# A change to a kernel

A Trainium2 kernel in raw Bass. Each change is traced through the code before it is run; then its result is given, and at the end why.

## The inputs

From the reference program:

~~~python
kernel_name = 'mk_adj_preln_d4_adj_r2_c59c73'
~~~

The reference program's inputs, by name, type and shape:

~~~text
x: float32 [64, 128, 128]
adj: int32 [64, 128, 128]
nodemask: float32 [64, 128]
L0_gnn_W: float32 [128, 128]
L0_gnn_b: float32 [128]
L0_gnn_a: float32 [256]
L1_gnn_W1: float32 [128, 128]
L1_gnn_b1: float32 [128]
L1_gnn_W2: float32 [128, 128]
L1_gnn_b2: float32 [128]
L1_gnn_Wu: float32 [128, 256]
L1_gnn_bu: float32 [128]
L2_gnn_W: float32 [128, 128]
L2_gnn_a_w: float32 [8, 256]
L2_gnn_a_b: float32 [8]
L3_gnn_W1: float32 [64, 128]
L3_gnn_b1: float32 [64]
L3_gnn_g1: float32 [64]
L3_gnn_be1: float32 [64]
L3_gnn_W2: float32 [1, 64]
L3_gnn_b2: float32 [1]
L3_gnn_Wg: float32 [128, 128]
L3_gnn_bg: float32 [128]
L3_gnn_gg: float32 [128]
L3_gnn_beg: float32 [128]
L3_gnn_Wt: float32 [128, 256]
L3_gnn_bt: float32 [128]
~~~

## The kernel

This version passes the check below. Parts that the changes do not touch are left out, as marked.

~~~python
from contextlib import ExitStack
import numpy as np
import concourse.bass as bass
from concourse import mybir
ALU = mybir.AluOpType
ACT = mybir.ActivationFunctionType
F32 = mybir.dt.float32
BF16 = mybir.dt.bfloat16
I32 = mybir.dt.int32
AX = mybir.AxisListType
B, N, C = 64, 128, 128
G = 4
QUADS = B // G
QC = G * N
EPS = 1e-5
# ... lines 16 to 25 stand in the diff
MAXED = (0, 2)
def done(n):
    return n + 1 + BIAS
def constants():
    bf = mybir.dt.np(BF16)
# ... lines 31 to 37 stand in the diff
    dmask = np.ones((N, HID), np.float32)
    dmask[N // 2:, HID - 1] = 0.0
    quarter, row = np.divmod(np.arange(N), 32)
    linrows = np.where(np.isin(row, (0, 2)), np.where(quarter < 2, 0.01, 1.0), 0.0).astype(np.float32).reshape(N, 1)
    slab, half, step, node = np.meshgrid(MAXED, range(2), range(8), range(N), indexing="ij")
    other = (node + 1 + 8 * slab + 32 * half + step) % N
    ends = (np.arange(N)[:, None] == node.reshape(1, -1)) * 1.0 + (np.arange(N)[:, None] == other.reshape(1, -1))
    return {
        "c_linrows": linrows,
        "c_ends": ends.astype(bf),
        "c_ident": np.eye(N, dtype=np.float32),
# ... lines 49 to 55 stand in the diff
class Parts:
    pass
def build(nc, a, out):
    with ExitStack() as ctx:
        k = Parts()
        k.a = a
        k.sb = lambda c, name, shape, dt: c.enter_context(nc.sbuf_tensor(name, shape, dt))
        k.ps = lambda c, name, shape, dt=F32: c.enter_context(nc.psum_tensor(name, shape, dt))
        k.sem = lambda name: ctx.enter_context(nc.semaphore(name))
        sb = lambda name, shape, dt=F32: k.sb(ctx, name, shape, dt)
        k.x = sb("x_all", [N, B * C])
        k.negm = sb("negm", [N, B * N], BF16)
        k.ident = sb("ident", [N, N])
# ... lines 69 to 73 left out
        k.centered, k.normed = k.sem("centered"), k.sem("normed")
        k.norm_sems = [k.sem(f"norm_{n}") for n in ("halves", "parts", "eps_added", "rooted")]
# ... lines 76 to 83 left out
        k.b2 = sb("l1_b2", [C, 1])
        k.wuT = sb("l1_wuT", [C, 2, C])
        k.bu = sb("l1_bu_bc", [N, C])
# ... lines 87 to 101 left out
def phase_load(nc, k, a):
    with ExitStack() as ctx:
# ... lines 104 to 113 left out
        loaded, turned, copied, folded, spread = (k.sem(n) for n in (
# ... lines 115 to 118 left out
        masked = k.sem("masked")
        x_in = [k.sem(f"x_in{i}") for i in range(DEPTH)]
        adj_in = [k.sem(f"adj_in{i}") for i in range(DEPTH)]
        turns = [
            (a["L0_gnn_W"], N, w0T[:, :]), (a["L1_gnn_W1"], N, k.w1T[:, :]), (a["L1_gnn_W2"], N, k.w2T[:, :]),
            (a["L1_gnn_Wu"][:, 0:C], N, k.wuT[:, 0, :]), (a["L1_gnn_Wu"][:, C:2 * C], N, k.wuT[:, 1, :]),
# ... lines 125 to 130 left out
        row = lambda v, n: v.rearrange("(o c) -> o c", o=1).broadcast_to([n, v.shape[0]])
        with nc.Block() as block:
            @block.sync
            def _(sp):
# ... lines 135 to 137 left out
                load(k.ident[:, :], a["c_ident"])
                load(k.identb[:, :], a["c_identb"])
                for i, (src, rows, _) in enumerate(turns):
                    load(raw[0:rows, i, :], src)
# ... lines 142 to 149 left out
                load(k.b2[:, :], col(a["L1_gnn_b2"], C))
                load(k.ab[:, :], col(a["L2_gnn_a_b"], HEADS))
                load(k.b0[:, :], row(a["L0_gnn_b"], N))
                load(k.bu[:, :], row(a["L1_gnn_bu"], N))
                load(k.bt[:, :], row(a["L3_gnn_bt"], N))
                for half in (0, HID):
                    rows = slice(half, half + HID)
                    load(k.pcol[rows, 0:1], col(a["L3_gnn_b1"], HID))
                    load(k.pcol[rows, 1:2], col(a["L3_gnn_g1"], HID))
# ... lines 159 to 176 left out
            def _(pe):
# ... lines 178 to 184 left out
                nc.tensor.transpose(ps[:, 3, N:N + B], nmraw[:, :], k.ident[0:B, 0:B]).then_inc(turned, 1)
# ... lines 186 to 190 left out
            def _(dve):
# ... lines 192 to 198 left out
                EARLY = QUADS - 4
# ... lines 200 to 215 left out
                nc.vector.tensor_reduce(k.c0[:, :], ps[:, 6, 0:2], AX.X, ALU.add).then_inc(spread, 1)
# ... lines 217 to 224 left out
def phase_norm(nc, k, layer):
    with ExitStack() as ctx:
        sb = lambda name: k.sb(ctx, f"n{layer}_{name}", [N, B], F32)
# ... lines 228 to 230 left out
        with nc.Block() as block:
            @block.vector
            def _(dve):
                mean = (k.stats[:, :, 1], k.stats[:, :, 4])
                summed = (k.stats[:, :, 2], k.stats[:, :, 5])
                nc.vector.tensor_tensor(msum[:, :], mean[0], mean[1], ALU.add)
                nc.vector.tensor_tensor(mdif[:, :], mean[0], mean[1], ALU.subtract)
                nc.vector.tensor_tensor(squares[:, :], summed[0], summed[1], ALU.add).then_inc(halves, 1)
# ... lines 239 to 243 left out
                nc.vector.scalar_tensor_tensor(out=ve[:, :], in0=apart[:, :], scalar=0.25, in1=within[:, :],
                                               op0=ALU.mult, op1=ALU.add).then_inc(eps_added, 1)
# ... lines 246 to 257 left out
def normalize(nc, k, pool, xn, layer, g):
    nc.gpsimd.tensor_tensor(quad_rows(xn), quad_rows(k.x[:, bass.ds(g * QC, QC)]), per_row(k.nmean, g),
                            ALU.add).then_inc(k.centered, 1)
    pool.wait_ge(k.centered, normalized(layer, g))
    nc.gpsimd.tensor_tensor(quad_rows(xn), quad_rows(xn), per_row(k.rstd, g), ALU.mult).then_inc(k.normed, 1)
def phase_gat(nc, k):
    phase_norm(nc, k, 0)
    with ExitStack() as ctx:
        sb = lambda name, shape, dt=F32: k.sb(ctx, "g_" + name, shape, dt)
        xn = sb("xn", [N, 2, QC])
        hT = sb("hT", [C, 2, QC])
# ... lines 269 to 277 left out
        sem = lambda name: k.sem("g_" + name)
        transposed, relued, h_mm, h_ready, e_mm, e_copied, leaky, negmax, expd = (sem(n) for n in (
            "transposed", "relued", "h_mm", "h_ready", "e_mm", "e_copied", "leaky", "negmax", "expd"))
        ex_turned, exT_ready, recip, scaled, out_mm, added = (sem(n) for n in (
# ... lines 282 to 293 left out
        with nc.Block() as block:
# ... lines 295 to 305 left out
            def _(pe):
                for s in (transposed, h_mm, e_mm, ex_turned, out_mm):
                    pe.sem_inc(s, BIAS)
                def turn(g, p):
                    pe.wait_ge(k.normed, normalized(0, g))
                    pe.wait_ge(relued, done(g - 1))
                    for i in range(G):
                        last = nc.tensor.transpose(psT[:, b(i)], xn[:, p, b(i)], k.ident[:, :])
                    last.then_inc(transposed, 1)
                def slot(g, p, exists):
                    q = 1 - p
                    if exists(4):
# ... lines 318 to 320 left out
                        pe.wait_ge(added, done(m - 1))
# ... lines 322 to 325 left out
                    if exists(3):
# ... lines 327 to 329 left out
                        for i in range(G):
                            last = nc.tensor.transpose(psD[:, b(i)], ex[:, q, b(i)], k.ident[:, :])
                        last.then_inc(ex_turned, 1)
                    if exists(0):
                        pe.wait_ge(relued, done(g))
                        pe.wait_ge(h_ready, done(g - 1))
                        for i in range(G):
                            last = nc.tensor.matmul(psH[:, b(i)], hT[:, p, b(i)], k.w0[:, :], start=True, stop=True)
                        last.then_inc(h_mm, 1)
                        pe.wait_ge(e_copied, done(g - 1))
                        nc.tensor.matmul(psE[:, :], k.wdst[:, :], hT[:, p, :], start=True, stop=False)
                        nc.tensor.matmul(psE[:, :], k.identb[:, :], k.negm[:, bass.ds(g * QC, QC)], start=False, stop=False)
                        for i in range(G):
                            last = nc.tensor.matmul(psE[:, b(i)], hT[:, p, b(i)], k.wsrc[:, :], start=False, stop=i == G - 1)
                        last.then_inc(e_mm, 1)
                    if exists(-1):
                        turn(g + 1, q)
                turn(0, 0)
                slots(pe, slot)
            @block.scalar
            def _(act):
                for s in (relued, e_copied, expd):
                    act.sem_inc(s, BIAS)
                def relu(g, p):
                    act.wait_ge(transposed, done(g))
                    act.wait_ge(e_mm, done(g - 2))
                    nc.scalar.activation(hT[:, p, :], psT[:, :], ACT.Relu).then_inc(relued, 1)
                def slot(g, p, exists):
                    if exists(2):
# ... lines 359 to 362 left out
                        for i in range(G):
                            last = nc.scalar.activation(ex[:, p, b(i)], el[:, p, b(i)], ACT.Exp, bias=nmx[:, p, i:i + 1],
                                                        accum_out=zs[:, p, i:i + 1])
                        last.then_inc(expd, 1)
                    if exists(0):
                        act.wait_ge(e_mm, done(g))
                        act.wait_ge(expd, done(g - 2))
                        nc.scalar.activation(el[:, p, :], psE[:, :], ACT.Identity, bias=k.c0[:, 0:1]).then_inc(e_copied, 1)
                    if exists(-1):
                        relu(g + 1, 1 - p)
                relu(0, 0)
                slots(act, slot)
            @block.vector
            def _(dve):
                for s in (h_ready, leaky, negmax, exT_ready, recip, scaled, added):
                    dve.sem_inc(s, BIAS)
                def slot(g, p, exists):
                    q = 1 - p
                    if exists(3):
# ... lines 382 to 386 left out
                        dve.wait_ge(added, done(m - 2))
                        nc.vector.tensor_tensor(rzm[:, q, :], rz[:, q, :], k.nmT[:, bass.ds(m * G, G)], ALU.mult).then_inc(scaled, 1)
                    if exists(1):
# ... lines 390 to 395 left out
                        nc.vector.tensor_reduce(nmx[:, q, :], el[:, q, :].rearrange("n (b c) -> n b c", c=N), AX.X, ALU.max,
                                                negate=True).then_inc(negmax, 1)
                    if exists(4):
# ... lines 399 to 401 left out
                        for i in range(G):
                            xs = k.x[:, bass.ds((m * G + i) * C, C)]
                            last = nc.vector.scalar_tensor_tensor(out=xs, in0=psO[:, b(i)], scalar=rzm[:, p, i:i + 1], in1=xs,
                                                                  op0=ALU.mult, op1=ALU.add)
                        last.then_inc(added, 1)
# ... lines 407 to 411 left out
                    if exists(4):
                        m = g - 4
                        dve.wait_ge(added, done(m))
                        ln_stats(nc, k, m)
                    if exists(0):
                        dve.wait_ge(h_mm, done(g))
                        nc.vector.tensor_tensor(
                            hs[:, bass.ds(g * QC, QC)].rearrange("n (b c) -> n b c", c=C),
                            psH[:, :].rearrange("n (b c) -> n b c", c=C),
                            k.b0[:, :].unsqueeze(1).broadcast_to([N, G, C]), ALU.add).then_inc(h_ready, 1)
                slots(dve, slot)
def phase_maxpass(nc, k):
# ... lines 424 to 443 stand in the diff
        consts, padded, transposed, relued, m2_mm, m2_copied, m1_mm, m1_copied = (sem(n) for n in (
# ... lines 445 to 454 stand in the diff
                for u in (0, 1):
                    quad(2 * t + (u + 1), 1 - u, True, True)
            quad(QUADS - 1, 1, True, False)
        with nc.Block() as block:
            @block.sync
            def _(sp):
                sp.dma_start(sel[:, :], k.a["c_sel"]).then_inc(consts, 16)
                sp.dma_start(nhot[:, :], k.a["c_nhot"]).then_inc(consts, 16)
                sp.wait_ge(consts, 32)
            @block.gpsimd
            def _(pool):
                def step(g, p):
                    pool.wait_ge(transposed, done(g - 2))
                    normalize(nc, k, pool, xn[:, p, :], 1, g)
                with pool.Fori(0, QUADS // 2) as t:
                    for u in (0, 1):
                        step(2 * t + u, u)
            @block.tensor
            def _(pe):
# ... lines 474 to 479 stand in the diff
                    for i in range(G):
                        last = nc.tensor.transpose(psF[:, b(i)], xn[:, p, b(i)], k.ident[:, :])
                    last.then_inc(transposed, 1)
                def second(g, p):
                    pe.wait_ge(relued, done(g))
                    nc.tensor.matmul(psF[:, :], k.w2T[:, :], hT[:, p, :], start=True, stop=True).then_inc(m2_mm, 1)
                def first(g, p):
                    pe.wait_ge(m2_copied, done(g))
# ... lines 488 to 503 stand in the diff
                def select(g, i, r):
                    n = (g * G + i) * NG + r
# ... lines 506 to 524 stand in the diff
                        if at + 1 < ITEMS:
                            prepare(g, *divmod(at + 1, NG))
# ... lines 527 to 539 stand in the diff
                first(0, 0)
                prepare(0, 0, 0)
                quads(pe, quad)
                update(QUADS - 1, 1)
            @block.scalar
            def _(act):
                for s in (relued, m2_copied, m1_copied, tT_ready, onehot_ready, mT_ready):
                    act.sem_inc(s, BIAS)
                act.wait_ge(consts, 32)
                def relu(g, p):
                    act.wait_ge(transposed, done(g))
                    act.wait_ge(u_mm, done(g - 2))
                    nc.scalar.activation(hT[:, p, :], psF[:, :], ACT.Relu).then_inc(relued, 1)
# ... lines 553 to 568 stand in the diff
                    nc.scalar.activation(flat(tableT), psTT[:, 0:w], ACT.Copy).then_inc(tT_ready, 1)
                    act.wait_ge(match_mm, done(n))
                    nc.scalar.activation(flat(onehot), psC[:, 0:w], ACT.Relu, bias=nhot[:, 0:1]).then_inc(onehot_ready, 1)
# ... lines 572 to 588 stand in the diff
                first(0, 0)
                quads(act, quad)
# ... lines 591 to 671 stand in the diff
                statistics(QUADS - 1)
def phase_heads(nc, k):
    phase_norm(nc, k, 2)
    with ExitStack() as ctx:
        sb = lambda name, shape, dt=F32: k.sb(ctx, "a_" + name, shape, dt)
        HC = HEADS * N
        ROWS = 3 * HEADS
        KR = ROWS + 3
        S2 = 32
        SR = S2 + HEADS
        xn = sb("xn", [N, 2, QC])
        hT = sb("hT", [C, QC])
# ... lines 684 to 697 left out
        bounced = k.sem("a_bounced")
        psF, psA, psO = (k.ps(ctx, "a_" + n, [N, QC]) for n in ("psF", "psA", "psO"))
        psE = k.ps(ctx, "a_psE", [N, 2, HC])
        sem = lambda name: k.sem("a_" + name)
        grounded, consts, cleared, transposed, relued, h_mm, h_ready, s_mm, s_split = (sem(n) for n in (
            "grounded", "consts", "cleared", "transposed", "relued", "h_mm", "h_ready", "s_mm", "s_split"))
        placed, e_mm, e_copied, leaky, negmax, expd = (sem(n) for n in (
            "placed", "e_mm", "e_copied", "leaky", "negmax", "expd"))
        recip, scaled, att_mm, att_ready, out_mm, added = (sem(n) for n in (
            "recip", "scaled", "att_mm", "att_ready", "out_mm", "added"))
# ... lines 708 to 720 left out
        with nc.Block() as block:
            @block.sync
            def _(sp):
# ... lines 724 to 727 left out
                for g in range(QUADS):
                    p = g % 2
                    sp.wait_ge(s_split, done(4 * g + 3))
                    for half, first in ((0, 0), (1, S2)):
                        sp.dma_start(bounce[p, half].rearrange("t h c -> h t c"), parts[first:first + HEADS, p, :, :]).then_inc(bounced, 16)
# ... lines 733 to 747 left out
            def _(pe):
# ... lines 749 to 752 left out
                def turn(g, p):
                    pe.wait_ge(k.normed, normalized(2, g))
                    pe.wait_ge(h_ready, done(g - 1))
                    for i in range(G):
                        last = nc.tensor.transpose(psF[:, b(i)], xn[:, p, b(i)], k.ident[:, :])
                    last.then_inc(transposed, 1)
                def node_scores(g):
                    pe.wait_ge(relued, done(g))
                    nc.tensor.matmul(psF[0:SR, :], wa[:, :], hT[:, :], start=True, stop=True).then_inc(s_mm, 1)
                def hidden(g):
                    pe.wait_ge(s_split, done(4 * g + 1))
                    for i in range(G):
                        last = nc.tensor.matmul(psF[:, b(i)], hT[:, b(i)], k.wl2[:, :], start=True, stop=True)
                    last.then_inc(h_mm, 1)
                def slot(g, p, i, behind, ahead):
                    n = g * G + i
                    if behind(0):
                        pe.wait_ge(placed, 32 * g + 32)
                        pe.wait_ge(leaky, done(n - 2))
                        for half in (0, 1):
                            at = psE[:, i % 2, half * 512:(half + 1) * 512]
# ... lines 774 to 779 left out
                    if behind(4):
                        pe.wait_ge(att_ready, done(n - 4))
                        if i == 0:
                            pe.wait_ge(added, done(g - 2))
# ... lines 784 to 803 left out
            def _(act):
                for s in (relued, h_ready, e_copied, expd):
                    act.sem_inc(s, BIAS)
                def relu(g):
                    act.wait_ge(transposed, done(g))
                    act.wait_ge(h_mm, done(g - 1))
                    nc.scalar.activation(hT[:, :], psF[:, :], ACT.Relu).then_inc(relued, 1)
                def hidden(g, p):
                    act.wait_ge(h_mm, done(g))
                    act.wait_ge(out_mm, done(G * g - (G + 1)))
                    nc.scalar.activation(hs[:, p, :], psF[:, :], ACT.Copy).then_inc(h_ready, 1)
                def slot(g, p, i, behind, ahead):
                    n = g * G + i
                    if behind(2):
# ... lines 818 to 821 left out
                        for h in range(HEADS):
                            last = nc.scalar.activation(ex[:, i % 2, b(h)], eu[:, i % 2, b(h)], ACT.Exp,
                                                        bias=nmx[:, i % 2, h:h + 1], accum_out=zs[:, i % 2, h:h + 1])
                        last.then_inc(expd, 1)
                    if behind(0):
                        act.wait_ge(e_mm, done(n))
                        act.wait_ge(expd, done(n - 2))
                        nc.scalar.activation(eu[:, i % 2, :], psE[:, i % 2, :], ACT.Relu, scale=0.99).then_inc(e_copied, 1)
# ... lines 830 to 837 left out
            def _(dve):
# ... lines 839 to 848 left out
                def split_scores(g, p, placed_before=True):
# ... lines 850 to 852 left out
                    nc.vector.tensor_scalar(parts[:, p, 0, :], psF[0:SR, :], ab[:, 0:1], None, ALU.add).then_inc(s_split, 1)
                    dve.wait_ge(s_split, done(4 * g))
                    nc.vector.scalar_tensor_tensor(out=rest[:, :], in0=psF[0:SR, :], scalar=ab[:, 0:1], in1=parts[:, p, 0, :],
                                                   op0=ALU.add, op1=ALU.subtract).then_inc(s_split, 1)
# ... lines 857 to 860 left out
                def finish(g):
                    dve.wait_ge(out_mm, done(g * G + (G - 1)))
                    xs = k.x[:, bass.ds(g * QC, QC)]
                    nc.vector.tensor_tensor(xs, psO[:, :], xs, ALU.add).then_inc(added, 1)
                    dve.wait_ge(added, done(g))
                    ln_stats(nc, k, g)
                def slot(g, p, i, behind, ahead):
# ... lines 868 to 883 left out
                    if behind(1):
                        m = n - 1
                        dve.wait_ge(e_copied, done(m))
                        nc.vector.scalar_tensor_tensor(out=eu[:, odd, :], in0=psE[:, odd, :], scalar=0.01, in1=eu[:, odd, :],
                                                       op0=ALU.mult, op1=ALU.add).then_inc(leaky, 1)
# ... lines 889 to 898 left out
DUP = N + HID
# ... lines 900 to 924 left out
def phase_pair_inputs(nc, k, hd, split, ends, p1T2):
    with ExitStack() as ctx:
        xn = k.sb(ctx, "i_xn", [N, 2, QC], F32)
        hT = k.sb(ctx, "i_hT", [C, 2, QC], F32)
        rest = k.sb(ctx, "i_rest", [N, 2, G * HID], F32)
        psT, psY = k.ps(ctx, "i_psT", [N, QC]), k.ps(ctx, "i_psY", [N, 2, QC])
        sem = lambda name: k.sem("i_" + name)
        consts, transposed, relued, copied, y_mm, high_ready, rest_ready, mid_ready, low_ready = (sem(n) for n in (
            "consts", "transposed", "relued", "copied", "y_mm", "high_ready", "rest_ready", "mid_ready", "low_ready"))
        b = lambda i: slice(i * N, (i + 1) * N)
        part = lambda g, t: split[:, bass.ds(g * (G * 3 * HID), G * 3 * HID)].rearrange("n (b t o) -> n b t o", b=G, t=3)[:, :, t, :]
        rows = lambda v: v.rearrange("n (b o) -> n b o", o=HID)
# ... lines 937 to 940 left out
        with nc.Block() as block:
# ... lines 942 to 969 left out
            def _(act):
                for s in (relued, high_ready):
                    act.sem_inc(s, BIAS)
                def step(g, p):
# ... lines 974 to 976 left out
                    nc.scalar.activation(hT[:, p, :], psT[:, :], ACT.Relu).then_inc(relued, 1)
                    act.wait_ge(y_mm, done(g))
                    nc.scalar.activation(part(g, 0), rows(psY[:, p, 0:G * HID]), ACT.Copy, scale=-1.0).then_inc(high_ready, 1)
                quads(act, step)
            @block.vector
            def _(dve):
# ... lines 983 to 985 left out
                def step(g, p):
# ... lines 987 to 996 left out
                    nc.vector.tensor_copy(part(g, 1), rows(rest[:, p, :])).then_inc(mid_ready, 1)
                    dve.wait_ge(mid_ready, done(g))
                    nc.vector.tensor_tensor(part(g, 2), rows(rest[:, p, :]), part(g, 1), ALU.subtract).then_inc(low_ready, 1)
                quads(dve, step)
def windows(hd, n, s):
    one = hd[:, bass.ds(n * DUP, N)]
    far = hd[:, bass.ds(n * DUP + (1 + DS * s), N)]
    part = list(one.ap)[0]
    return (bass.AP(one.tensor, one.offset, [part, [0, 2], [0, DS], [1, N]]),
            bass.AP(far.tensor, far.offset, [part, [HID // 2, 2], [1, DS], [1, N]]))
def phase_pair_hidden(nc, k, hd, split, ends, p1T2, hidden, alpha, beta, diag0):
    with ExitStack() as ctx:
        sb = lambda name, shape, dt=F32: k.sb(ctx, "v_" + name, shape, dt)
# ... lines 1010 to 1022 left out
        psS = k.ps(ctx, "v_psS", [N, 512])
        sem = lambda name: k.sem("v_" + name)
        cleared, consts, sub_done, vabs_done, aabs_done, max_done, w_mm, evacuated, squared, totals, folded, algebra, rooted, own_mm = (sem(n) for n in (
            "cleared", "consts", "sub_done", "vabs_done", "aabs_done", "max_done", "w_mm", "evacuated", "squared", "totals", "folded", "algebra", "rooted", "own_mm"))
        weighed = sem("weighed")
        stored = [sem(f"stored{s}") for s in range(SLABS)]
# ... lines 1029 to 1035 left out
        with nc.Block() as block:
# ... lines 1037 to 1055 left out
            def _(dve):
# ... lines 1057 to 1061 left out
                def step(n, buf0):
                    def larger(s):
                        one, far = windows(hd, n, s)
                        dve.wait_ge(w_mm, done((n - 1) * SLABS + s))
                        nc.vector.tensor_tensor(slab(s), one, far, ALU.max).then_inc(max_done, 1)
                    def subtract(s):
                        one, far = windows(hd, n, s)
                        dve.wait_ge(w_mm, done((n - 1) * SLABS + s))
                        nc.vector.tensor_tensor(slab(s), one, far, ALU.subtract).then_inc(sub_done, 1)
# ... lines 1071 to 1080 left out
                nc.vector.tensor_reduce(tot[:, 1:2], hsq[:, :], AX.X, ALU.add).then_inc(totals, 1)
# ... lines 1082 to 1087 left out
                b1, g1, be1, w2, b2 = (k.pcol[:, i:i + 1] for i in range(5))
# ... lines 1089 to 1131 left out
            def _(pe):
# ... lines 1133 to 1167 left out
                nc.tensor.matmul(psS[:, 4:5], spread[0:HID, :], ones[0:HID, 0:1], start=True, stop=True).then_inc(own_mm, 1)
def phase_pair_scores(nc, k, hd, hy, hidden, alpha, beta, diag0, scratch, ystats):
    with ExitStack() as ctx:
        sb = lambda name, shape, dt=F32: k.sb(ctx, "s_" + name, shape, dt)
# ... lines 1172 to 1180 left out
        rows = sb("rows", [N, 512])
# ... lines 1182 to 1194 left out
        sem = lambda name: k.sem("s_" + name)
        consts, cleared, set_up, unfolded, prefilled, arelu_done, vrelu_done, affine_done, leaky_done, p0_mm, p1_mm = (sem(n) for n in (
            "consts", "cleared", "set_up", "unfolded", "prefilled", "arelu_done", "vrelu_done", "affine_done", "leaky_done", "p0_mm", "p1_mm"))
        rows_ready, turned, rot_ready, fwd_ready, m_mm, negmax, expd = (sem(n) for n in (
            "rows_ready", "turned", "rot_ready", "fwd_ready", "m_mm", "negmax", "expd"))
        recip, dg_ready, att_mm, att_ready, hg_mm, hg_ready, y_mm, y_ready, counted = (sem(n) for n in (
            "recip", "dg_ready", "att_mm", "att_ready", "hg_mm", "hg_ready", "y_mm", "y_ready", "counted"))
        hx_ready = sem("hx_ready")
        loaded = [sem(f"loaded{i}") for i in range(4)]
        written = [sem("written0"), sem("written1")]
        back = [sem("back0"), sem("back1")]
# ... lines 1206 to 1217 left out
        with nc.Block() as block:
# ... lines 1219 to 1259 left out
            def _(dve):
# ... lines 1261 to 1278 left out
                nc.vector.scalar_tensor_tensor(out=rowbias[:, :], in0=psA[:, 1:2], scalar=linrows[:, 0:1], in1=k.pcol[:, 4:5],
                                               op0=ALU.mult, op1=ALU.add).then_inc(set_up, 1)
# ... lines 1281 to 1285 left out
                def step(n, p, t, zero, one, two, three, four, five, six, seven):
# ... lines 1287 to 1301 left out
                    if six:
# ... lines 1303 to 1308 left out
                        nc.vector.tensor_scalar(dg[:, p, :], k.ident[:, :], rz[:, p:p + 1], None, ALU.mult).then_inc(dg_ready, 1)
                    if five:
# ... lines 1311 to 1313 left out
                        nc.vector.tensor_reduce(nmx[:, q:q + 1], psM[:, 0:N], AX.X, ALU.max, negate=True).then_inc(negmax, 1)
# ... lines 1315 to 1327 left out
                    if four:
# ... lines 1329 to 1331 left out
                        nc.vector.tensor_tensor(fwd[:, p, :], wide[:, p, 0:N], wide[:, p, N:2 * N], ALU.add).then_inc(fwd_ready, 1)
                graphs(dve, step)
            @block.scalar
            def _(act):
# ... lines 1336 to 1342 left out
                def step(n, p, t, zero, one, two, three, four, five, six, seven):
# ... lines 1344 to 1349 left out
                    if one:
# ... lines 1351 to 1353 left out
                        nc.scalar.activation(rows[:, :], psR[:, q, :], ACT.Identity, bias=rowbias[:, 0:1]).then_inc(rows_ready, 1)
# ... lines 1355 to 1357 left out
                    if seven:
                        m = n - 7
                        act.wait_ge(y_mm, done(m))
                        nc.scalar.activation(hy[:, bass.ds(m * C, C)], psA[:, 128:256], ACT.Identity,
                                             bias=k.pcol[:, 5:6]).then_inc(y_ready, 1)
# ... lines 1363 to 1376 left out
            def _(pe):
# ... lines 1378 to 1393 left out
                def second(m, p):
                    pe.wait_ge(leaky_done, done(2 * m + 1))
                    for q in range(4):
                        last = nc.tensor.matmul(psR[32 * q:32 * q + 32, p, :], place[:, 1, :],
                                                hid[:, 2 + q // 2, (q % 2) * 512:(q % 2) * 512 + 512], start=False, stop=True)
                    last.then_inc(p1_mm, 1)
# ... lines 1400 to 1435 left out
def phase_output(nc, k, hd, hy, ystats, out):
    with ExitStack() as ctx:
        sb = lambda name, shape, dt=F32: k.sb(ctx, "o_" + name, shape, dt)
# ... lines 1439 to 1444 left out
        psU = k.ps(ctx, "o_psU", [N, 2, 512])
        sem = lambda name: k.sem("o_" + name)
        algebra, rooted, scaled, leaky, h_copied, u_mm, biased, res_ready = (sem(n) for n in (
            "algebra", "rooted", "scaled", "leaky", "h_copied", "u_mm", "biased", "res_ready"))
        stored = [sem("stored0"), sem("stored1")]
# ... lines 1450 to 1454 left out
        with nc.Block() as block:
            @block.vector
            def _(dve):
# ... lines 1458 to 1473 left out
                def relu(g, p):
                    dve.wait_ge(scaled, done(g))
                    nc.vector.scalar_tensor_tensor(out=yn[:, p, :], in0=yn[:, p, :], scalar=0.01, in1=yn[:, p, :],
                                                   op0=ALU.mult, op1=ALU.max).then_inc(leaky, 1)
                def step(g, p, t, next=True):
                    if next:
                        relu(g + 1, 1 - p)
                    dve.wait_ge(u_mm, done(g))
                    dve.wait_ge(res_ready, done(g - 2))
                    nc.vector.tensor_tensor(
                        t1[:, p, :].rearrange("n (b c) -> n b c", c=C), psU[:, p, :].rearrange("n (b c) -> n b c", c=C),
                        k.bt[:, :].unsqueeze(1).broadcast_to([N, G, C]), ALU.add).then_inc(biased, 1)
                    dve.wait_ge(biased, done(g))
                    dve.wait_ge(stored[p], 16 * t + 16)
                    nc.vector.tensor_tensor(res[:, p, :], t1[:, p, :], k.x[:, bass.ds(g * QC, QC)], ALU.add).then_inc(res_ready, 1)
# ... lines 1489 to 1495 left out
            def _(pool):
                pool.sem_inc(h_copied, BIAS)
                def step(g, p, t):
                    pool.wait_ge(u_mm, done(g - 2))
# ... lines 1500 to 1504 left out
            def _(act):
# ... lines 1506 to 1509 left out
                def step(g, p, t):
                    act.wait_ge(u_mm, done(g - 2))
# ... lines 1512 to 1515 left out
            def _(pe):
                pe.sem_inc(u_mm, BIAS)
                def step(g, p, t):
                    pe.wait_ge(h_copied, done(g))
                    pe.wait_ge(leaky, done(g))
                    pe.wait_ge(biased, done(g - 2))
# ... lines 1522 to 1524 left out
                    last.then_inc(u_mm, 1)
# ... lines 1526 to 1555 left out
~~~

## The check

Each version is built for the chip and then run in the instruction-level simulator with its race detector on. The run must end, and the outputs must be finite and agree with the reference within bounds. A version can fail by a data race, a semaphore race, a deadlock, NaN or inf, wrong values, a read of memory that it has not written, or a refusal by the build. The simulator fills memory that was never written with NaN and refuses most reads of bytes that still belong to an earlier tile. The race detector takes semaphore waits and drains, with what follows from them, as order. Queue order serves between TensorE's matmuls and transposes, except in the row-tile case below; on another engine it does not order a compute instruction's write after an earlier compute instruction's read, whatever the distance. It also counts as data races, when nothing orders them, two engines on one PSUM bank and 32-partition quadrant, reads included; two matmuls from different row tiles of one tiling mode into one bank and quadrant; and two Pool instructions in which different Q7 cores both read or both write the same 16 partitions, the cores being counted from each operand's start partition. A wait on an engine's compute instruction covers its earlier compute instructions. Most reads of SBUF or PSUM bytes last written under another tensor's name are refused, padding included.

## Change 1, to the kernel above

~~~diff
--- before.py
+++ after.py
@@ -16,10 +16,10 @@
 BIG = float(2.0 ** 60)
 LOWEST = -3.0e38
 HEADS = 8
-BLK = 6
-NBLK = (N + BLK - 1) // BLK
+BLK = 5
+NBLK = 28
 SUB = 2 ** BLK
-NCH = NBLK // 2
+NCH = NBLK // 4
 NG = (NCH + 3) // 4
 HID = C // 2
 BIAS = 12
@@ -31,7 +31,7 @@
     subset = np.arange(SUB)
     sel = np.zeros((N, NBLK * SUB), np.float32)
     for j in range(N):
-        blk, t = divmod(j, BLK)
+        t, blk = divmod(j, NBLK)
         sel[j, blk * SUB:(blk + 1) * SUB] = 2.0 * ((subset >> t) & 1) - 1.0
     nhot = 1.0 - sum((subset >> t) & 1 for t in range(BLK))
     blockind = np.tile(np.repeat(np.eye(HEADS), QC, axis=1), (3, 1))
@@ -49,7 +49,7 @@
         "c_identb": np.eye(N, dtype=np.float32).astype(bf),
         "c_sel": sel.astype(bf),
         "c_blockind": blockind.astype(bf),
-        "c_nhot": np.tile(nhot, 2).astype(np.float32).reshape(N, 1),
+        "c_nhot": np.tile(nhot, 4).astype(np.float32).reshape(N, 1),
         "c_dmask": dmask,
         "c_fold": np.tile(np.eye(HID, dtype=np.float32), (2, 2)),
     }
@@ -424,20 +424,20 @@
     phase_norm(nc, k, 1)
     with ExitStack() as ctx:
         sb = lambda name, shape, dt=F32: k.sb(ctx, "m_" + name, shape, dt)
-        PADN = NBLK * BLK
         xn = sb("xn", [N, 2, QC])
         hT = sb("hT", [C, 2, QC])
         m1 = sb("m1", [C, 2, QC])
-        m2 = sb("m2", [C, 2, G, PADN])
+        m2 = sb("m2", [C, 2, QC])
         table = sb("table", [C, G, NBLK, SUB])
         tableT = sb("tableT", [N, 2, 4, C])
         onehot = sb("onehot", [N, 2, 4, N])
-        part = sb("part", [C, G, NG, N])
+        part = sb("part", [C, 2, NG, N])
         mx = sb("mx", [C, QC])
+        both = sb("both", [C, QC])
         mT = sb("mT", [C, 2, QC])
-        upd = sb("upd", [N, QC])
         sel = sb("sel", [N, NCH * 128], BF16)
         nhot = sb("nhot", [N, 1])
+        one = sb("one", [1, N])
         psF, psTT, psC, psU = (k.ps(ctx, "m_" + n, [N, QC]) for n in ("psF", "psTT", "psC", "psU"))
         psS = k.ps(ctx, "m_psS", [N, 4, 512])
         sem = lambda name: k.sem("m_" + name)
@@ -445,10 +445,11 @@
             "consts", "padded", "transposed", "relued", "m2_mm", "m2_copied", "m1_mm", "m1_copied"))
         grown, tabled, t_turned, tT_ready, match_mm, onehot_ready = (sem(n) for n in (
             "grown", "tabled", "t_turned", "tT_ready", "match_mm", "onehot_ready"))
-        selected, reduced, merged, summed, mT_ready, u_mm, biased, added = (sem(n) for n in (
-            "selected", "reduced", "merged", "summed", "mT_ready", "u_mm", "biased", "added"))
+        selected, reduced, merged, summed, mT_ready, u_mm, added = (sem(n) for n in (
+            "selected", "reduced", "merged", "summed", "mT_ready", "u_mm", "added"))
         b = lambda i: slice(i * N, (i + 1) * N)
         ITEMS = G * NG
+        chunks = lambda r: range(4 * r, min(4 * r + 4, NCH))
         def quads(eng, quad):
             quad(0, 0, False, True)
             with eng.Fori(0, QUADS // 2 - 1) as t:
@@ -474,6 +475,7 @@
                 for s in (transposed, m2_mm, m1_mm, t_turned, match_mm, selected, u_mm):
                     pe.sem_inc(s, BIAS)
                 pe.wait_ge(consts, 32)
+                pe.wait_ge(padded, 1)
                 def turn(g, p):
                     pe.wait_ge(k.normed, normalized(1, g))
                     pe.wait_ge(m1_copied, done(g - 1))
@@ -488,16 +490,15 @@
                     nc.tensor.matmul(psF[:, :], k.w1T[:, :], hT[:, p, :], start=True, stop=True).then_inc(m1_mm, 1)
                 def prepare(g, i, r):
                     n = (g * G + i) * NG + r
-                    chunks = range(4 * r, min(4 * r + 4, NCH))
                     if r == 0:
                         pe.wait_ge(tabled, done(g * G + i))
                     pe.wait_ge(tT_ready, done(n - 1))
-                    for c in chunks:
+                    for c in chunks(r):
                         last = nc.tensor.transpose(psTT[:, b(c % 4)],
-                                                   table[:, i, 2 * c:2 * c + 2, :].rearrange("z q s -> z (q s)"), k.ident[:, :])
+                                                   table[:, i, 4 * c:4 * c + 4, :].rearrange("z q s -> z (q s)"), k.ident[:, :])
                     last.then_inc(t_turned, 1)
                     pe.wait_ge(onehot_ready, done(n - 1))
-                    for c in chunks:
+                    for c in chunks(r):
                         last = nc.tensor.matmul(psC[:, b(c % 4)], sel[:, c * 128:(c + 1) * 128],
                                                 k.mask1[:, bass.ds((g * G + i) * N, N)], start=True, stop=True)
                     last.then_inc(match_mm, 1)
@@ -506,19 +507,21 @@
                     par = (i * NG + r) % 2
                     pe.wait_ge(tT_ready, done(n))
                     pe.wait_ge(onehot_ready, done(n))
-                    pe.wait_ge(reduced, done(n - 2))
-                    for c in range(4 * r, min(4 * r + 4, NCH)):
-                        for q in (0, 1):
+                    pe.wait_ge(reduced, done(n - 1))
+                    for c in chunks(r):
+                        for q in range(4):
                             rows = slice(SUB * q, SUB * q + SUB)
-                            last = nc.tensor.matmul(psS[:, 2 * par + q, b(c % 4)], tableT[rows, par, c % 4, :],
+                            last = nc.tensor.matmul(psS[:, q, b(c % 4)], tableT[rows, par, c % 4, :],
                                                     onehot[rows, par, c % 4, :], start=True, stop=True)
                     last.then_inc(selected, 1)
                 def update(g, p):
+                    pe.wait_ge(added, done(g - 1))
+                    nc.tensor.matmul(psU[:, :].rearrange("n (b c) -> n b c", c=C), one[:, :],
+                                     k.bu[0:1, :].unsqueeze(1).broadcast_to([1, G, C]), start=True, stop=False)
                     pe.wait_ge(mT_ready, done(g))
-                    pe.wait_ge(biased, done(g - 1))
                     for i in range(G):
-                        nc.tensor.matmul(psU[:, b(i)], hT[:, p, b(i)], k.wuT[:, 0, :], start=True, stop=False)
-                        last = nc.tensor.matmul(psU[:, b(i)], mT[:, p, b(i)], k.wuT[:, 1, :], start=False, stop=True)
+                        nc.tensor.matmul(psU[:, b(i)], hT[:, p, b(i)], k.wuT[:, 0, :], start=False, stop=False)
+                        last = nc.tensor.matmul(psU[:, b(i)], mT[:, p, b(i)], k.wuT[:, 1, :], start=False, stop=i == G - 1)
                     last.then_inc(u_mm, 1)
                 def quad(g, p, prev, next):
                     for at in range(ITEMS):
@@ -527,13 +530,13 @@
                         elif next:
                             prepare(g + 1, 0, 0)
                         select(g, *divmod(at, NG))
-                        if at == NG - 1 and prev:
+                        if at == 0 and next:
+                            turn(g + 1, 1 - p)
+                        if at == 1 and prev:
                             update(g - 1, 1 - p)
-                        if at == NG - 1 and next:
-                            turn(g + 1, 1 - p)
-                        if at == NG and next:
+                        if at == 2 and next:
                             second(g + 1, 1 - p)
-                        if at == NG + 1 and next:
+                        if at == 3 and next:
                             first(g + 1, 1 - p)
                 turn(0, 0)
                 second(0, 0)
@@ -553,16 +556,14 @@
                 def second(g, p):
                     act.wait_ge(m2_mm, done(g))
                     act.wait_ge(tabled, done(g * G - (G + 1)))
-                    act.wait_ge(padded, 1)
-                    nc.scalar.activation(m2[:, p, :, 0:N], psF[:, :].rearrange("z (b n) -> z b n", n=N), ACT.Identity,
-                                         bias=k.b2[:, 0:1]).then_inc(m2_copied, 1)
+                    nc.scalar.activation(m2[:, p, :], psF[:, :], ACT.Identity, bias=k.b2[:, 0:1]).then_inc(m2_copied, 1)
                 def first(g, p):
                     act.wait_ge(m1_mm, done(g))
                     act.wait_ge(summed, done(g - 2))
                     nc.scalar.activation(m1[:, p, :], psF[:, :], ACT.Identity, bias=k.b1[:, 0:1]).then_inc(m1_copied, 1)
                 def item(g, at):
                     n = g * ITEMS + at
-                    w = min(4, NCH - 4 * (at % NG)) * N
+                    w = len(chunks(at % NG)) * N
                     flat = lambda t: t[:, at % 2, :, :].rearrange("r c n -> r (c n)")[:, 0:w]
                     act.wait_ge(t_turned, done(n))
                     act.wait_ge(selected, done(n - 2))
@@ -572,17 +573,17 @@
                 def update(g, p):
                     act.wait_ge(summed, done(g))
                     act.wait_ge(u_mm, done(g - 2))
-                    nc.scalar.activation(mT[:, p, :], mx[:, :], ACT.Relu).then_inc(mT_ready, 1)
+                    nc.scalar.activation(mT[:, p, :], both[:, :], ACT.Relu).then_inc(mT_ready, 1)
                 def quad(g, p, prev, next):
                     for at in range(ITEMS):
                         item(g, at)
                         if at == 1 and prev:
                             update(g - 1, 1 - p)
-                        if at == NG and next:
+                        if at == 2 and next:
                             relu(g + 1, 1 - p)
-                        if at == NG + 1 and next:
+                        if at == 3 and next:
                             second(g + 1, 1 - p)
-                        if at == NG + 2 and next:
+                        if at == 4 and next:
                             first(g + 1, 1 - p)
                 relu(0, 0)
                 second(0, 0)
@@ -591,81 +592,88 @@
                 update(QUADS - 1, 1)
             @block.vector
             def _(dve):
-                for s in (tabled, reduced, merged, summed, biased, added):
+                for s in (tabled, reduced, merged, summed, added):
                     dve.sem_inc(s, BIAS)
+                nc.vector.memset(one[:, :], 1.0)
                 nc.vector.memset(table[:].rearrange("z b k s -> z (b k s)"), 0.0).then_inc(padded, 1)
                 dve.wait_ge(padded, 1)
-                nc.vector.memset(table[:, :, 0:NBLK, 0], LOWEST)
-                nc.vector.memset(m2[:, :, :, N:PADN].rearrange("z p b j -> z (p b) j"), LOWEST).then_inc(padded, 1)
+                nc.vector.memset(table[:, :, 0:NBLK, 0], LOWEST).then_inc(padded, 1)
                 dve.wait_ge(padded, 2)
                 def tables(g, p, i, steps=range(BLK)):
                     n = g * G + i
                     if steps[0] == 0:
                         dve.wait_ge(m2_copied, done(g))
                         dve.wait_ge(t_turned, done(n * NG - ((G - 1) * NG + 1)))
-                    node = m2[:, p, i, :].rearrange("z (k t) -> z k t", t=BLK)
                     for t in steps:
                         w = 2 ** t
+                        blocks = min(NBLK, N - NBLK * t)
+                        node = m2[:, p, i * N + NBLK * t:i * N + NBLK * t + blocks].unsqueeze(2)
                         if t > 0:
                             dve.wait_ge(grown, n * (BLK - 1) + t)
-                        nc.vector.tensor_tensor(table[:, i, 0:NBLK, w:2 * w], table[:, i, 0:NBLK, 0:w],
-                                                node[:, :, t:t + 1].broadcast_to([C, NBLK, w]),
+                        nc.vector.tensor_tensor(table[:, i, 0:blocks, w:2 * w], table[:, i, 0:blocks, 0:w],
+                                                node.broadcast_to([C, blocks, w]),
                                                 ALU.max).then_inc(grown if t < BLK - 1 else tabled, 1)
                 def reduce(g, at):
                     n = g * ITEMS + at
                     i, r = divmod(at, NG)
-                    w = min(4, NCH - 4 * r) * N
+                    w = len(chunks(r)) * N
                     dve.wait_ge(selected, done(n))
-                    dve.wait_ge(merged, done(g * G + (i - G)))
-                    nc.vector.tensor_reduce(
-                        part[:, i, r, :],
-                        psS[:, 2 * (at % 2):2 * (at % 2) + 2, 0:w].rearrange("z q (c i) -> z i q c", i=N),
-                        AX.XY, ALU.max).then_inc(reduced, 1)
+                    dve.wait_ge(merged, done(g * G + (i - 2)))
+                    nc.vector.tensor_reduce(part[:, i % 2, r, :], psS[:, :, 0:w].rearrange("z q (c i) -> z i q c", i=N),
+                                            AX.XY, ALU.max).then_inc(reduced, 1)
                 def merge(g, i):
                     dve.wait_ge(reduced, done(g * ITEMS + (i * NG + (NG - 1))))
-                    dve.wait_ge(mT_ready, done(g - 1))
-                    nc.vector.tensor_reduce(mx[:, b(i)], part[:, i, :, :].rearrange("z r i -> z i r"), AX.X,
-                                            ALU.max).then_inc(merged, 1)
+                    dve.wait_ge(summed, done(g - 1))
+                    nc.vector.tensor_tensor(mx[:, b(i)], part[:, i % 2, 0, :], part[:, i % 2, 1, :], ALU.max).then_inc(merged, 1)
                 def add_own(g, p):
                     dve.wait_ge(merged, done(g * G + (G - 1)))
-                    nc.vector.tensor_tensor(mx[:, :], mx[:, :], m1[:, p, :], ALU.add).then_inc(summed, 1)
+                    dve.wait_ge(mT_ready, done(g - 1))
+                    nc.vector.tensor_tensor(both[:, :], mx[:, :], m1[:, p, :], ALU.add).then_inc(summed, 1)
                 def update(g):
                     dve.wait_ge(u_mm, done(g))
-                    dve.wait_ge(added, done(g - 1))
-                    nc.vector.tensor_tensor(
-                        upd[:, :].rearrange("n (b c) -> n b c", c=C), psU[:, :].rearrange("n (b c) -> n b c", c=C),
-                        k.bu[:, :].unsqueeze(1).broadcast_to([N, G, C]), ALU.add).then_inc(biased, 1)
-                    dve.wait_ge(biased, done(g))
                     xs = k.x[:, bass.ds(g * QC, QC)]
-                    nc.vector.scalar_tensor_tensor(out=xs, in0=upd[:, :], scalar=0.0, in1=xs, op0=ALU.max,
+                    nc.vector.scalar_tensor_tensor(out=xs, in0=psU[:, :], scalar=0.0, in1=xs, op0=ALU.max,
                                                    op1=ALU.add).then_inc(added, 1)
                 def statistics(g):
                     dve.wait_ge(added, done(g))
                     ln_stats(nc, k, g)
                 EARLY, LATE = range(BLK - 2), range(BLK - 2, BLK)
                 def quad(g, p, prev, next):
-                    def ahead(i, steps):
-                        if next:
-                            tables(g + 1, 1 - p, i, steps)
                     for at in range(ITEMS):
                         reduce(g, at)
-                        if at % NG == NG - 1:
-                            merge(g, at // NG)
                         if at == 0:
                             if prev:
                                 add_own(g - 1, 1 - p)
-                            tables(g, p, G - 1, EARLY)
+                            tables(g, p, 2, LATE)
                         if at == 1:
-                            tables(g, p, G - 1, LATE)
-                        if at == 3 and prev:
-                            update(g - 1)
-                        if at == 4 and prev:
-                            statistics(g - 1)
-                        if at >= 5 and at < 5 + 2 * (G - 1):
-                            i, half = divmod(at - 5, 2)
-                            ahead(i, LATE if half else EARLY)
-                for i in range(G - 1):
+                            merge(g, 0)
+                            tables(g, p, 3, EARLY)
+                        if at == 2:
+                            tables(g, p, 3, LATE)
+                        if at == 3:
+                            merge(g, 1)
+                            if next:
+                                tables(g + 1, 1 - p, 0, EARLY)
+                        if at == 4:
+                            if prev:
+                                update(g - 1)
+                            if next:
+                                tables(g + 1, 1 - p, 0, LATE)
+                        if at == 5:
+                            merge(g, 2)
+                            if next:
+                                tables(g + 1, 1 - p, 1, EARLY)
+                            if prev:
+                                statistics(g - 1)
+                        if at == 6 and next:
+                            tables(g + 1, 1 - p, 1, LATE)
+                        if at == 7:
+                            merge(g, 3)
+                            if next:
+                                tables(g + 1, 1 - p, 2, EARLY)
+                for i in range(2):
                     tables(0, 0, i)
+                tables(0, 0, 2, EARLY)
                 quads(dve, quad)
                 add_own(QUADS - 1, 1)
                 update(QUADS - 1)
~~~

### Trace

1. Hunks in order.
 - Constants: BLK 5, NBLK 28, SUB 32, NCH = 28//4 = 7, NG = (7+3)//4 = 2, so ITEMS = 8.
 - `sel` maps node j to `t, blk = divmod(j, 28)`; `c_nhot` is tiled 4 times.
 - Buffers: `m2` [C,2,512], `part` [C,2,2,N], new `both` and `one`; `upd` is gone.
 - Semaphore `biased` is gone; `padded` gains a PE waiter and loses its ACT waiter.
 - PE: four row tiles in `select`, a bias matmul in `update`, new slots for `turn`, `update`, `second`, `first`.
 - ACT: `second` writes a flat `m2`, `update` reads `both`, slots move.
 - DVE: new table walk, part rotation, merge by `tensor_tensor`, fused update, new schedule.

2. Shapes. `sel` is NBLK*SUB = 896 wide, and NCH*128 = 896. `np.tile(nhot, 4)` is 4*32 = 128 rows. Chunk c holds blocks 4c..4c+3, at row 32q+s. The transposed `table[:, i, 4*c:4*c+4, :]` gives the same rows, so table and one-hot agree. j = 127 gives t = 4, blk = 15, so 16 blocks have five members and 12 have four. `min(NBLK, N - NBLK * t)` gives 28,28,28,28,16, and t = 4 reads nodes 112..127, inside the slice.

3. Could a four-member block select its unfilled entries 16..31? Their bit 4 adds one to the popcount, but no node feeds it; the score is at most popcount-1, and with `nhot` it is at most 0, which Relu makes 0. The entries hold 0.0 from the full memset of `table`, so neither NaN nor a stray value enters. An empty match takes LOWEST, written at index 0 after `dve.wait_ge(padded, 1)`; readers come after `dve.wait_ge(padded, 2)`.

4. `padded`. The first increment covers `memset(one)` ahead of it on DVE, so PE's `wait_ge(padded, 1)` orders its read of `one`. The second increment follows DVE's own wait for the first; each threshold has one meaning. ACT no longer needs it, as `m2` has no padding.

5. `select` and banks. `psS[:, q, ...]` is bank q, and row tile q always goes there: no two row tiles share a bank. Rows start at 0, 32, 64, 96, positions that the Trainium skill lists as legal for row tiles. All four banks are rewritten on each item, so `wait_ge(reduced, done(n - 1))` replaces n-2: reduce n-1 has finished reading before the write. For r = 1, w = 384; columns 0..383 are written by c = 4..6 and only those are read. tableT slot at%2 is rewritten after `selected` done(n-2).

6. Bias matmul. `one[:, :]` is [1,128] and `k.bu[0:1, :]` broadcast is [1,4,128], both fp32 on partition 0; the output is 128 x 512 fp32, one bank. start=True clears the bank and writes all 512 columns; later matmuls with start=False then add, which the Trainium skill's PSUM rules give for set bits. Does a K=1 tile followed by K=128 matmuls collide in psU? The tiles belong to different tiling modes, and the K=128 tile includes row group 0, so they are not two separate row tiles of one mode. The check names only different row tiles of one mode; queue order stands. The only other K=32 writers go to psS. The bank's former reader is DVE's fused update, and `pe.wait_ge(added, done(g - 1))` orders it.

7. Removed `biased`. The waits that went: PE's on psU, now on `added`; DVE's on `upd`, which no longer exists. The fused `scalar_tensor_tensor` takes psU as its one PSUM input and k.x from SBUF, after `u_mm`. max with 0 then add equals the old pair.

8. `part` rotation. reduce(g, i) waits `merged` done(4g+i-2). For i = 0 that is merge(g-1, 2), slot 0, made at at = 5. For i = 1, merge(g-1, 3), at = 7. For i = 2, merge(g, 0), at = 1, before at = 4. For i = 3, merge(g, 1), at = 3, before at = 6. At g = 0 done(-2) = 11, below BIAS 12. merge waits for the second reduce, whose index is 8g+2i+1.

9. `mx` and `both`. merge waits `summed` done(g-1); add_own(g-1) runs at at = 0, merge(g,0) at at = 1. add_own waits `mT_ready` done(g-1) before overwriting `both`. Is m1 ready for add_own? ACT copies it before the items of quad g; tT_ready, selected, reduced and merged carry that order. ACT `first` waits `summed` done(g-2) before reusing the slot.

10. Tables. Order of n: prologue 0, 1, 2 EARLY; then 2 LATE, 3 EARLY, 3 LATE, next 0, 1, 2 EARLY. It is sequential, so `grown` n*4+t counts right: n = 2 LATE waits 11 and 12 for t = 3, 4. Reuse of table slot i waits `t_turned` index 2n-7; for n = 4g+4 that is 8g+1, the former owner's last transpose. `m2` reuse waits `tabled` index 4g-1 for quad g+1, the last table of quad g-1.

11. Does the moved schedule deadlock? Middle quad g:
 - at 0: PE prepares 1, selects 0, turns g+1 (needs `m1_copied` of g, made last quad). DVE reduces 0, does add_own and table 2.
 - at 1: PE prepares 2 (table 1 made last quad), selects 1, update waits `mT_ready`; ACT gives it after item 1, whose inputs precede it on PE.
 - at 2: ACT relu needs `u_mm` g-1, from PE at 1; PE `second` then follows.
 - at 3: PE prepares 4 (table 2, DVE at 0), selects 3, waits `m2_copied`; ACT gives it after item 3. DVE's table for g+1 waits for that same copy.
 - at 5: prepare 6 needs table 3, DVE at 2. At 7: prepare of g+1 needs its table 0, DVE at 4.
 None waits on something behind its own block.

12. First and last trips. g = 0 has prev False; all negative done() values are at or below 12. g = 15 skips the lookahead; add_own(15) waits merged index 63, PE update(15) waits `added` 14, made at at = 4. The epilogue is ordered the same way on the three engines.

13. Space shrinks: `table` goes from 22528 to 14336 bytes; `both` replaces `upd`. The body of `ln_stats` is left out; its call still follows `wait_ge(added, done(g))`.

14. No fault has been found. The riskiest new access is the K=1 bias matmul sharing psU with K=128 accumulation; the start=True over the whole bank and the `added` wait close it. Next is the single-buffered psS, closed by `reduced` done(n - 1). The forecast is a pass.

Verdict before the run: it passes the check (chance of passing: 87 in 100).

### Result

The version passed the check. It also gave the right result on a Trainium2 chip.

## Why change 1 passed

A near version deadlocked:

~~~text
DeadlockException: Deadlock detected!
simulate(): machine quiescent with 10 timeline(s) still parked — deadlock:
  Core 0: PE waits for ACT, ACT waits for PE.
  The program has branches, so an instruction said to be still to come may never run.
  Core 0: PE is stuck at I-1788 (Matmult, kernel.py:487): m_relued (Sem138) is 14 and must be >= 15. ACT I-2659 (Activation, kernel.py:555) would add 1, but ACT is stuck at it; 1 more instruction would add to it.
[cut]
~~~

From that version to this one:

~~~diff
--- before.py
+++ after.py
@@ -522,5 +522,5 @@
                     for i in range(G):
                         nc.tensor.matmul(psU[:, b(i)], hT[:, p, b(i)], k.wuT[:, 0, :], start=False, stop=False)
-                        last = nc.tensor.matmul(psU[:, b(i)], mT[:, p, b(i)], k.wuT[:, 1, :], start=False, stop=True)
+                        last = nc.tensor.matmul(psU[:, b(i)], mT[:, p, b(i)], k.wuT[:, 1, :], start=False, stop=i == G - 1)
                     last.then_inc(u_mm, 1)
                 def quad(g, p, prev, next):
@@ -533,9 +533,9 @@
                         if at == 0 and next:
                             turn(g + 1, 1 - p)
-                        if at == 1 and next:
-                            second(g + 1, 1 - p)
                         if at == 1 and prev:
                             update(g - 1, 1 - p)
                         if at == 2 and next:
+                            second(g + 1, 1 - p)
+                        if at == 3 and next:
                             first(g + 1, 1 - p)
                 turn(0, 0)
@@ -578,11 +578,11 @@
                     for at in range(ITEMS):
                         item(g, at)
-                        if at == 1 and next:
-                            relu(g + 1, 1 - p)
                         if at == 1 and prev:
                             update(g - 1, 1 - p)
                         if at == 2 and next:
+                            relu(g + 1, 1 - p)
+                        if at == 3 and next:
                             second(g + 1, 1 - p)
-                        if at == 3 and next:
+                        if at == 4 and next:
                             first(g + 1, 1 - p)
                 relu(0, 0)
~~~

The easiest place to break was the order of `update(g - 1, ...)` against the look-ahead for quad g + 1. ACT's `relu(g + 1)` waits `act.wait_ge(u_mm, done(g - 2))`, which for that argument means PE's `update(g - 1)`. That update waits `mT_ready` from ACT's `update(g - 1)`, and PE's `second(g + 1)` waits `relued`. The code's own waits fix one order: ACT update, PE update, relu, second.

This version keeps it on both queues: both updates run at `at == 1`, and PE's `second` and ACT's `relu` at `at == 2`.

The near version put `second` and `relu` ahead of the updates, all at `at == 1`. Quad 0 survives: prev is False and `relu(1)` needs only done(-1) = 12. In quad 1, PE needs `m_relued` at done(2) = 15 and sees 14. ACT is parked at the activation that would add one. The message as printed does not name ACT's semaphore. `relu(2)` has two waits, and the one on `transposed` is met by `turn(2)`, which PE issues ahead of `second(2)`; so it is `u_mm`, needing done(0) = 13, which comes only from PE's `update(0)`, queued behind `second(2)`.

Moving PE alone would leave a cycle, since `update(0)` needs `mT_ready`, queued on ACT behind `relu(2)` (not run). The `stop` flag edit has no part in these waits.

The trace in hindsight. The forecast was right. Step 11 decided it: its line "ACT relu needs `u_mm` g-1, from PE at 1; PE `second` then follows" is the very order that the near version broke, and its line for at 1 covers the `mT_ready` link. Step 12 covers the first trip. Recounted: done(-2) = 11, table reuse index 2n-7, `grown` waits 11 and 12, merged index 63, and 22528 to 14336 bytes all hold. The result settles the doubt of step 6 about the K=1 bias matmul sharing psU with K=128 accumulation, in the simulator and on the chip. Step 13 left the body of `ln_stats` open as unprinted; the verdict did not rest on it.

To carry over. When pipeline stages are moved to earlier slots in in-order engine queues, check for each moved stage that every increment it waits on, followed back through the other engine, is issued ahead of anything blocked by that stage. Do it on the first trip where the negative-index waits stop passing freely.
